# A change to a kernel

A Trainium2 kernel in raw Bass. Each change is traced through the code before it is run; then its result is given, and at the end why.

## The inputs

The reference program's inputs, by name, type and shape:

~~~text
L0_attn_hidden_states: float32 [4, 512, 512]
L0_attn_Wq: float32 [512, 2048]
L0_attn_Wk: float32 [512, 2048]
L0_attn_Wv: float32 [512, 2048]
L0_attn_Wo: float32 [2048, 512]
L0_attn_bo: float32 [512]
L0_ffn_gate_w: float32 [8, 512]
L0_ffn_gate_proj_w: float32 [8, 256, 512]
L0_ffn_up_proj_w: float32 [8, 256, 512]
L0_ffn_down_proj_w: float32 [8, 512, 256]
L0_c: float32 [4, 512]
L0_wmod: float32 [512, 3072]
L1_attn_W_in: float32 [1024, 512]
L1_attn_W_out: float32 [512, 1024]
L1_attn_A_theta: float32 [2, 512, 16]
L1_attn_B_real: float32 [2, 512, 16]
L1_attn_B_imag: float32 [2, 512, 16]
L1_attn_C_real: float32 [2, 512, 16]
L1_attn_C_imag: float32 [2, 512, 16]
L1_attn_norm_w: float32 [512]
L1_ffn_w_gate: float32 [512, 2048]
L1_ffn_w_up: float32 [512, 2048]
L1_ffn_w_down: float32 [2048, 512]
L1_c: float32 [4, 512]
L1_wmod: float32 [512, 3072]
~~~

## The kernel

This version passes the check below. Parts that the changes do not touch are left out, as marked.

~~~python
from contextlib import ExitStack
import concourse.bass as bass
from concourse import mybir
F32 = mybir.dt.float32
F32R = mybir.dt.float32r
BF16 = mybir.dt.bfloat16
I32 = mybir.dt.int32
U32 = mybir.dt.uint32
ALU = mybir.AluOpType
ACT = mybir.ActivationFunctionType
AX_X = mybir.AxisListType.X
P = 128
NB = 4
S = 512
H = 512
NT = S // P
NC = H // P
GA = 8
GE = 8
GD = 4
HD = 64
VW = 2 * HD + 2
# ... lines 23 to 26 left out
HI, LO = 0, 1
# ... lines 28 to 31 left out
NSA, NSB, NSD = 4, 4, 6
BASE_B = NSA * GA
# ... lines 34 to 51 left out
def tail_of(stage, g, b):
    if b > 0:
        return (stage, g, b - 1) if stage != "C" else None
    if isinstance(g, int) and g == 0:
        return {"A": None, "B": ("A", GA - 1, 3), "C": ("B", GE - 1, 3), "D": None}[stage]
    return stage, g - 1, 3
def plan_ring():
    at, n = {("ln", 0, 0): 0, ("ln", 0, 1): NT}, 2 * NT
    for stage, groups in (("A", GA), ("B", GE), ("C", 1), ("D", GD)):
# ... lines 61 to 76 left out
RING = plan_ring()
# ... lines 78 to 105 left out
def build(nc, x_in, wa, wbe, wdn, winout, coef, cT, wmod0, wmod1, gwT, bo, norm_w, out, rows_d):
    with ExitStack() as ctx:
        def sb(name, shape, dt=F32):
            return ctx.enter_context(nc.sbuf_tensor(name, shape, dt))
        def sem(name):
            return ctx.enter_context(nc.semaphore(name))
        x = sb("x", [P, NB * NT, H])
        hT = sb("hT", [P, 2, NC, NB * S], F32R)
        stage = sb("stage", [P, 2, 1024])
        tmp = sb("tmp", [P, 2, S])
        row = sb("row", [P, 2, H])
        xn = sb("xn", [P, NT, H])
        ident = sb("ident", [P, P])
        modc = sb("modc", [P, 4, 2, NC, NB])
        scT = sb("scT", [P, 2, NC, NB])
        cTs = sb("cTs", [P, 2, NC, NB])
        kcoef = sb("kcoef", [P, 8])
# ... lines 123 to 146 left out
        (W1a, mstage) = shared([lambda a: a("W1a", [P, 4096], F32R), lambda a: a("mstage", [P, 4, 1024])])
        hold1 = sb("hold1", [P, 4096])
        W1b = sb("W1b", [P, 4096], F32R)
        (W2, (prow, ptmp)) = shared([lambda a: a("W2", [P, 4096], F32R),
                                     lambda a: (a("prow", [NB, 6, H]), a("ptmp", [NB, 2, H]))])
# ... lines 152 to 171 left out
        M = W1b[:, :].rearrange("p (s c n) -> p s c n", s=2, c=NC)
# ... lines 173 to 175 left out
        bank = [ctx.enter_context(nc.psum_tensor(f"bank{i}", [P, 512], F32)) for i in range(8)]
        TAIL = bank[2:4]
        YB = [0, 1, 4, 5, 6, 7]
# ... lines 179 to 187 left out
        col_done = sem("mod_columns_done")
# ... lines 189 to 198 left out
        split_hi = sem("split_hi")
        split_done = sem("split_done")
        row_full = [sem(f"row_full{i}") for i in range(2)]
        crow_full = [sem(f"crow_full{i}") for i in range(3)]
        ring_full = sem("ring_full")
        ring_read = sem("ring_read")
        ring_done = sem("ring_done")
        ln_chain = sem("ln_chain")
# ... lines 207 to 213 stand in the diff
        kvmm = sem("a_kv_accumulated")
        kvb_hi = sem("a_kvb_hi")
        kvb_lo = sem("a_kvb_lo")
        nn_full = sem("a_norm_num_full")
        r_max = sem("a_norm_clipped")
        r_rec = sem("a_norm_inverted")
        o_num = sem("a_out_normalised")
        o_hi = sem("a_out_hi")
        o_lo = sem("a_out_lo")
        bo_add = sem("a_bias_added")
        bg_full = sem("b_gate_full")
        bu_full = sem("b_up_full")
# ... lines 226 to 230 left out
        m_loaded = [sem(f"m_loaded{i}") for i in range(4)]
        m_scaled = sem("m_scaled")
# ... lines 233 to 243 left out
        du_full = sem("d_up_full")
# ... lines 245 to 254 left out
        def _(sp):
# ... lines 256 to 264 left out
            def raw(n, j, src, size):
                if not (isinstance(n, int) and n < 2):
                    sp.wait_ge(split_done, n - 1)
                sp.dma_start(stage[:, j % 2, 0:size], src).then_inc(stage_full[j % 2], 16)
# ... lines 269 to 301 left out
            def m_load(n):
                if n >= 4:
                    sp.wait_ge(m_used, n - 3)
                else:
                    sp.wait_ge(pj_full, 6 * NB * GA)
# ... lines 307 to 343 left out
        def _(pe):
# ... lines 345 to 359 left out
            def ln_transposes(k, b):
                n0 = RING[("ln", k, b)]
                pe.wait_ge(xn_ready, ln_index(k, b) + 1)
                for c in range(NC):
                    o = ring_slot(n0 + c, (n0 + c) % 2)
                    for t in range(NT):
                        last = pe.transpose(o[:, t * P:(t + 1) * P], xn[:, t, c * P:(c + 1) * P], ident[:, :])
# ... lines 367 to 369 left out
            def router(b):
# ... lines 371 to 374 left out
                for t in range(NT):
                    for c in range(NC):
                        last = mm3(o[:, t * 8:(t + 1) * 8], hcol(c, b, t), lambda s, c=c: gw[:, s, c, :],
# ... lines 378 to 386 left out
            def pro():
                pe.wait_ge(silu_c, 1)
                cols, rows = COL_KIND, ROW_PART
                for n in range(12):
# ... lines 391 to 393 left out
                    if kind in cols:
                        k, sc = 2 * layer + cols[kind] // 2, cols[kind] % 2
                        o = bank[0 if k == 0 else 1]
                        for m in range(NC):
                            at = ((k % 4) * 2 + sc) * 16 + m * NB
                            for c in range(NC):
                                last = pe.matmul(o[:, at:at + NB], w[:, c, m * P:(m + 1) * P],
# ... lines 401 to 413 left out
            def tail_a(g, b, n0):
# ... lines 415 to 418 left out
                for t in range(NT):
                    o = ring_slot(n0 + t, par_of("A", g, b, t))
                    for c in range(2):
                        last = mm3(o[:, :], lambda h, c=c: ot[:, h, c, t * P:(t + 1) * P],
                                   lambda h, c=c: wo[:, h, c, :], c == 0, c == 1)
                    last.then_inc(ring_full, 1)
            def tails(stage_, g, b):
# ... lines 426 to 428 left out
                n0 = ring_before(stage_, g, b)
                {"A": tail_a, "B": tail_b, "D": tail_d}[tail[0]](tail[1], tail[2], n0)
            def step_a(g, b):
# ... lines 432 to 439 left out
                def accumulate(t):
# ... lines 441 to 443 left out
                    for pair in range(2):
                        last = mm3(bank[4][:, pair * VW:(pair + 1) * VW],
# ... lines 446 to 449 left out
                for t in range(NT):
                    if not (first and b == 0 and t < 2):
                        pe.wait_ge(pj_lo, s * 6 + (t - 1))
                    for c in range(NC):
                        last = mm3(bank[t % 2][:, :], hcol(c, b, t), lambda h, c=c: wkv[:, h, c, :],
# ... lines 455 to 460 left out
                for pair in range(2):
                    pe.wait_ge(pj_lo, s * 6 + (3 + pair))
                    for c in range(NC):
                        last = mm3(bank[pair][:, :], lambda h, c=c: wq[:, h, c, pair * P:(pair + 1) * P],
# ... lines 465 to 476 left out
            def tail_b(e, b, n0):
# ... lines 478 to 481 left out
                for t in range(NT):
                    o = ring_slot(n0 + t, par_of("B", e, b, t))
                    for i in range(2):
                        last = mm3(o[:, :], lambda h, i=i: ab[:, h, i, t * P:(t + 1) * P],
                                   lambda h, i=i: Wd[:, h, i, :], i == 0, i == 1)
                    last.then_inc(ring_full, 1)
            def step_b(e, b):
# ... lines 489 to 492 left out
                for i in range(2):
# ... lines 494 to 500 left out
                    for u, o, full in ((0, bank[i], bg_full), (1, bank[4 + i], bu_full)):
                        for c in range(NC):
                            last = mm3(o[:, :], lambda h, c=c: gu[:, i, h, u, c, :], hrow(c, b),
# ... lines 504 to 507 left out
                if first:
                    for n in range(4 * b, 4 * b + 4):
                        half, ic = n // 8, n % 8
                        pe.wait_ge(m_scaled, n + 1)
                        if n == 0:
                            pe.wait_ge(o_lo, 2 * NB * GA)
                        if n == 8:
                            pe.wait_ge(m_lo, 2)
                        for j in range(2):
                            m = 2 * half + j
                            last = pe.matmul(bank[6 + j][:, :], mstage[:, n % 4, m * P:(m + 1) * P],
                                             mstage[:, n % 4, 512:1024], start=ic == 0, stop=ic == 7)
                        last.then_inc(m_used, 1)
            def step_c(b):
                need_h(2, b)
                if b == 0:
                    pe.wait_ge(m_lo, 4)
                    pe.wait_ge(b_p, 2 * NB * GE)
                tails("C", 0, b)
                for t in range(NT):
# ... lines 528 to 530 left out
                    for c in range(NC):
                        last = mm3(bank[YB[n % 6]][:, :], hcol(c, b, t), lambda h, c=c: M[:, h, c, :],
                                   c == 0, c == NC - 1)
                    last.then_inc(y_full, 1)
                extras("C", 0, b)
            def tail_d(g, b, n0):
                s = g * NB + b
                pe.wait_ge(d_lo, s * 4 + 4)
                if b == 0:
                    pe.wait_ge(split_done, g * NSD + (BASE_D + 6))
                for t in range(NT):
                    o = ring_slot(n0 + t, par_of("D", g, b, t))
                    for r in range(4):
                        last = mm3(o[:, :], lambda h, r=r: ad[:, r, h, t * P:(t + 1) * P],
                                   lambda h, r=r: wdd[:, h, r, :], r == 0, r == 3)
                    last.then_inc(ring_full, 1)
            def step_d(g, b):
# ... lines 548 to 553 left out
                for r in range(4):
                    if b == 0:
                        pe.wait_ge(split_done, g * NSD + (BASE_D + r + 1))
                    if not (first and b == 0 and r < 2):
                        pe.wait_ge(d_h, s * 4 + (r - 1))
                    for u, o, full in ((0, bank[r % 2], dg_full), (1, bank[4 + r % 2], du_full)):
                        for c in range(NC):
                            last = mm3(o[:, :], lambda h, c=c: gud[r // 2][:, r % 2, h, u, c, :], hrow(c, b),
                                       c == 0, c == NC - 1)
                        last.then_inc(full, 1)
# ... lines 564 to 569 left out
        def _(act):
            def load_row(stage_, g, b):
                kind = {"A": R_GA0, "B": R_GB0, "D": R_GB1}[stage_]
                if stage_ == "A" and isinstance(g, int) and g == 0:
                    if b == 0:
                        act.wait_ge(rows_stored, 16)
                    if b >= 2:
                        act.wait_ge(ring_read, RING[("tail", "A", 0, b - 2)] + NT)
                elif isinstance(g, int) and g == 0 and b < 2:
                    prev = {"B": ("A", GA - 1), "D": ("B", GE - 1)}[stage_]
                    act.wait_ge(ring_read, RING[("tail", *prev, b + 2)] + NT)
                elif b >= 2:
                    act.wait_ge(ring_read, ring_at(stage_, g, b - 2) + NT)
                elif isinstance(g, int):
                    act.wait_ge(ring_read, RING[("tail", stage_, g - 1, b + 2)] + NT)
                else:
                    act.wait_ge(ring_read, g * (NB * NT) + (RING[("tail", stage_, 0, b + 2)] - NB * NT + NT))
                act.dma_start(row[:, b % 2, :], rows_d[kind, b, :].partition_broadcast(P)) \
                    .then_inc(row_full[b % 2], 16)
            def wsplit(count, j, dst, size):
                act.wait_ge(stage_full[j % 2], count)
                act.activation(dst, stage[:, j % 2, 0:size], ACT.Copy).then_inc(split_hi, 1)
            def split_a(g, j):
                dst = (W1a[:, 0:1024], W1a[:, 1024:2048], W1b[:, 0:1024], W1b[:, 2048:3072])[j]
                wsplit(g * 32 + 16 * (j // 2 + 1), j, dst, 1024)
            def split_b(e, j):
                dst = (W2[:, 0:1024], W2[:, 2048:3072], Wd[:, HI, 0, :], Wd[:, HI, 1, :])[j]
                wsplit(e * 32 + (8 * BASE_B + 16 * (j // 2 + 1)), j, dst, (1024, 1024, 512, 512)[j])
            def split_d(g, j):
                w = (W1a, W1a, W1b, W1b)[j] if j < 4 else None
                dst = w[:, (j % 2) * 2048:(j % 2) * 2048 + 1024] if j < 4 else \
                    W2[:, (j - 4) * 1024:(j - 3) * 1024]
# ... lines 602 to 610 stand in the diff
                act.activation(pe8[:, :, :], lg[:, :, :], ACT.Exp).then_inc(rt_exp, 1)
            def extras(stage_, g, b):
                ln = layernorms(stage_, g, b)
# ... lines 614 to 618 left out
            def pro():
# ... lines 620 to 624 left out
                for j in range(2):
                    split_a(0, j)
                ln_out(0, 0)
                split_a(0, 2)
                split_a(0, 3)
# ... lines 630 to 636 stand in the diff
                    .then_inc(crow_full[which], 16)
            def ln_c_rows(stage_, g, b):
                ln = layernorms(stage_, g, b)
# ... lines 640 to 648 stand in the diff
                    if not (first and b == 0 and t < 2):
                        act.wait_ge(kvmm, s * 4 + (t - 1))
                    act.activation(kt[:, t % 2, HI, :], bank[t % 2][:, 0:256], ACT.Relu)
# ... lines 652 to 658 stand in the diff
                    act.activation(qt[:, HI, pair, :], bank[pair][:, :], ACT.Relu).then_inc(pj_hi, 1)
                act.wait_ge(kvmm, s * 4 + 4)
                if first and b == 0:
                    act.wait_ge(aconst, 1)
                kv = bank[4][:, 0:2 * VW].rearrange("p (a n) -> p a n", a=2)
# ... lines 664 to 697 stand in the diff
                    act.wait_ge(b_p, s * 2 + (i + 1))
                    act.activation(ab[:, HI, i, :], pr[:, i, :], ACT.Copy).then_inc(b_hi, 1)
# ... lines 700 to 710 stand in the diff
                    for j in range(2):
                        m = (b - 1) + j
                        act.wait_ge(m_used, 8 * (m // 2 + 1))
                        act.activation(M[:, HI, m, :], bank[6 + j][:, :], ACT.Copy).then_inc(m_hi, 1)
# ... lines 715 to 731 left out
            def step_d(g, b):
# ... lines 733 to 735 left out
                if first and b == 0:
                    act.wait_ge(y_full, NT * NB)
                    split_d(0, 2)
                    split_d(0, 3)
                for r in range(4):
                    act.wait_ge(dg_full, s * 4 + (r + 1))
                    if first and b == 0 and r == 0:
                        act.wait_ge(ring_done, RING[("tail", "B", GE - 1, 3)] + NT)
# ... lines 744 to 749 stand in the diff
                for r in range(4):
                    if r == 0:
                        act.wait_ge(d_h, s * 4 + 4)
                        if ln:
                            act.wait_ge(ring_full, RING[("ln", *ln)] + NC)
# ... lines 755 to 757 left out
                if tail_of("D", g, b):
                    act.wait_ge(ring_full, ring_before("D", g, b) + NT)
                if first and b == 0:
                    act.wait_ge(c_add, NT * NB)
                for r in range(4):
                    act.wait_ge(d_sp, s * NSP + (NSP - 3 + r))
                    act.activation(ad[:, r, HI, :], hh[:, r, :], ACT.Copy).then_inc(d_hi, 1)
# ... lines 765 to 774 stand in the diff
            def link(ins, sem_, count):
                ins.then_inc(sem_, 1)
                dve.wait_ge(sem_, count)
            chain = {"ln": 0, "p": 0, "rt": 0}
# ... lines 779 to 785 stand in the diff
            def inv_sqrt():
                seq(dve.tensor_scalar(rstd[:, :].bitcast(I32), ve[:, :].bitcast(I32), -0.5, MAGIC,
                                      ALU.mult, ALU.add), "ln")
                for _ in range(3):
                    seq(dve.tensor_tensor(na[:, :], ve[:, :], rstd[:, :], ALU.mult), "ln")
# ... lines 791 to 794 left out
            def ln_stats(k, b, t):
                if t == 0:
# ... lines 797 to 800 left out
                    else:
                        prev = {1: ("A", GA - 1), 2: ("B", GE - 1)}[k]
                        dve.wait_ge(ring_done, RING[("tail", *prev, b)] + NT)
                seq(dve.bn_stats(st6[:, t, :], x[:, b * NT + t, :]), "ln")
                seq(dve.bn_aggr(mv[:, t, :], st6[:, t, :]), "ln")
            def ln_apply(k, b):
                seq(dve.tensor_scalar(ve[:, :], mv[:, :, 1], EPS, None, ALU.add), "ln")
# ... lines 808 to 838 stand in the diff
                dve.tensor_tensor(lg[:, :, :], lg[:, :, :], m4[:, 0, :].unsqueeze(2).to_broadcast([P, NT, 8]),
                                  ALU.subtract).then_inc(rt_sub, 1)
                dve.wait_ge(rt_exp, b + 1)
                seq(dve.tensor_reduce(m4[:, 0, :], pe8[:, :, :], AX_X, ALU.add), "rt")
                seq(dve.reciprocal(m4[:, 1, :], m4[:, 0, :]), "rt")
                seq(dve.tensor_tensor(pe8[:, :, :], pe8[:, :, :], m4[:, 1, :].unsqueeze(2).to_broadcast([P, NT, 8]),
# ... lines 845 to 852 left out
                seq(dve.reciprocal(m4[:, 1, :], m4[:, 0, :]), "rt")
                seq(dve.tensor_tensor(sel[:, 0, :, :], sel[:, 0, :, :], sel[:, 1, :, :], ALU.add), "rt")
                seq(dve.tensor_tensor(pe8[:, :, :], pe8[:, :, :], m4[:, 1, :].unsqueeze(2).to_broadcast([P, NT, 8]),
                                      ALU.mult), "rt")
                seq(dve.tensor_tensor(rw[:, b * NT:(b + 1) * NT, :], pe8[:, :, :], sel[:, 0, :, :], ALU.mult), "rt")
# ... lines 858 to 864 stand in the diff
            def pro():
                for e in range(8):
# ... lines 867 to 877 left out
                def columns(n, k, sc):
# ... lines 879 to 881 left out
                    dve.tensor_scalar(modc[:, k, sc, :, :], src, float(sc), None, ALU.add).then_inc(col_done, 1)
                columns(2, 0, 0)
                columns(2, 0, 1)
                def fetch(i, dst):
                    dve.wait_ge(rowp_full, i + 1)
                    ins = dve.tensor_copy(dst, bank[6 + i % 2][0:NB, :])
                    link(ins, rowp_done, i + 1)
                def gate(v, dst, done=None):
# ... lines 890 to 892 left out
                    ins = dve.scalar_tensor_tensor(out=dst, in0=ptmp[:, 1, :], scalar=-1.0, in1=v,
                                                   op0=ALU.add, op1=ALU.mult)
                    if done:
                        ins.then_inc(done, 1)
# ... lines 897 to 915 left out
                    columns(8, k, sc)
                dve.wait_ge(col_full, 8)
# ... lines 918 to 928 stand in the diff
                    ln_stats(*ln, t)
                    if t == NT - 1:
                        ln_apply(*ln)
            def tail_evac(stage_, g, b, t):
                tail = tail_of(stage_, g, b) if stage_ != "end" else ("D", GD - 1, 3)
                if tail is None:
                    return
                n0 = ring_before(stage_, g, b) if stage_ != "end" else RING[("tail", "D", GD - 1, 3)]
                ts, tg, tb = tail
                key = RING[("tail", ts, tg if isinstance(tg, int) else 1, tb)]
                par = (key + t) % 2
# ... lines 940 to 946 stand in the diff
                                             op0=ALU.mult, op1=ALU.mult).then_inc(ring_read, 1)
                elif ts == "A" and isinstance(tg, int) and tg == GA - 1:
                    if t == 0 and tb == 0:
                        dve.wait_ge(bo_loaded, 16)
                    link(dve.tensor_tensor(tmp[:, par, :], TAIL[par][:, :], bor[:, :], ALU.add),
                         bo_add, tb * NT + t + 1)
                    dve.tensor_tensor(tmp[:, par, :], tmp[:, par, :], row[:, tb % 2, :], ALU.mult) \
                        .then_inc(ring_read, 1)
# ... lines 955 to 960 stand in the diff
                    dve.wait_ge(pj_hi, s * 6 + (t + 1))
                    dve.scalar_tensor_tensor(out=kt[:, t % 2, LO, :], in0=bank[t % 2][:, 0:256], scalar=0.0,
                                             in1=kt[:, t % 2, HI, :].bitcast(F32), op0=ALU.max, op1=ALU.subtract)
# ... lines 964 to 975 stand in the diff
                    q = slice(lo, lo + HD)
                    dve.tensor_tensor(kvb[q, LO, :, 0, q], kv[q, :, q], kvb[q, HI, :, 0, q].bitcast(F32),
                                      ALU.subtract)
                    last = dve.tensor_tensor(kvb[q, LO, :, 1, q], kv[q, :, P:P + 1].to_broadcast([HD, 2, HD]),
                                             kvb[q, HI, :, 1, q].bitcast(F32), ALU.subtract)
                last.then_inc(kvb_lo, 1)
                for t in range(NT):
# ... lines 983 to 1015 stand in the diff
                        link(dve.tensor_copy(rwe[:, :], rw[:, :, bass.ds(e, 1)].rearrange("p t a -> p (t a)")),
                             rwe_done, e)
                for i in range(2):
                    dve.wait_ge(b_hi, s * 2 + (i + 1))
                    dve.tensor_tensor(ab[:, LO, i, :], pr[:, i, :], ab[:, HI, i, :].bitcast(F32),
                                      ALU.subtract).then_inc(b_lo, 1)
# ... lines 1022 to 1031 stand in the diff
                            dve.wait_ge(m_hi, m + 1)
                            dve.tensor_tensor(M[:, LO, m, :], bank[6 + j][:, :], M[:, HI, m, :].bitcast(F32),
                                              ALU.subtract).then_inc(m_lo, 1)
            def step_c(b):
# ... lines 1036 to 1042 left out
                seq(dve.tensor_scalar(ve[:, :], ssum[:, :], 1.0 / H, EPS_RMS, ALU.mult, ALU.add), "ln")
                inv_sqrt()
                dve.wait_ge(crow_full[2], 16 * (b + 1))
                for t in range(NT):
                    n = NT * b + t
                    if n >= 2:
                        dve.wait_ge(c_add, n - 1)
# ... lines 1050 to 1056 stand in the diff
                    dve.wait_ge(du_full, s * 4 + (r + 1))
                    dve.wait_ge(d_silu, s * 4 + (r + 1))
                    dve.tensor_tensor(hh[:, r, :], hh[:, r, :], bank[4 + r % 2][:, :], ALU.mult).then_inc(d_h, 1)
                    early("D", g, b, r)
                done = [0]
                def op(ins):
                    done[0] += 1
                    ins.then_inc(d_sp, 1)
# ... lines 1065 to 1106 left out
            def epi():
                for t in range(NT):
                    tail_evac("end", GD - 1, 3, t)
            walk(dve, pro, step_a, step_b, step_c, step_d, epi)
        @block.gpsimd
        def _(pool):
            def lo_part(dst, src, hi):
# ... lines 1114 to 1119 stand in the diff
                off = (2048, 2048, 1024, 1024)[j]
# ... lines 1121 to 1130 stand in the diff
                    w, at = (W1a, W1a, W1b, W1b)[j], (j % 2) * 2048
                    wsplit(n, j, w[:, at + 1024:at + 2048], w[:, at:at + 1024], 1024)
                else:
                    at = (j - 4) * 1024
                    wsplit(n, j, W2[:, 2048 + at:2048 + at + 1024], W2[:, at:at + 1024], 1024)
            def ln_out(k, b):
                n0 = RING[("ln", k, b)]
                for c in range(NC):
                    pool.wait_ge(h_hi, ln_index(k, b) * NC + c + 1)
# ... lines 1140 to 1152 stand in the diff
                    ln_out(*ln)
                rt = routed(stage_, g, b)
                if rt is not None:
                    n = RING[("rt", rt)]
                    pool.wait_ge(ring_read, n + 1)
                    pool.tensor_copy(lg[:, :, :], tmp[:, n % 2, 0:NT * 8].rearrange("p (t e) -> p t e", t=NT)) \
                        .then_inc(ring_done, 1)
            def add_tail(tail, n0):
                ts, tg, tb = tail
                key = RING[("tail", ts, tg if isinstance(tg, int) else 1, tb)]
                for t in range(NT):
                    pool.wait_ge(ring_read, n0 + t + 1)
                    xt = x[:, tb * NT + t, :]
                    pool.tensor_tensor(xt, xt, tmp[:, (key + t) % 2, :], ALU.add).then_inc(ring_done, 1)
# ... lines 1167 to 1170 left out
            def pro():
# ... lines 1172 to 1178 left out
                pool.tensor_copy(gw[:, HI, :, :], gwr[:, :, :]).then_inc(gw_hi_s, 1)
                pool.wait_ge(gw_hi_s, 1)
                lo_part(gw[:, LO, :, :], gwr[:, :, :], gw[:, HI, :, :]).then_inc(gw_ready, 1)
                split_a(0, 0)
                split_a(0, 1)
                ln_out(0, 0)
                split_a(0, 2)
# ... lines 1186 to 1210 stand in the diff
                if b < 2:
                    split_d(0, b)
                for t in range(NT):
                    n = NT * b + t
                    pool.wait_ge(y_read, n + 1)
                    xt = x[:, NT * b + t, :]
                    pool.tensor_tensor(xt, xt, ct[:, n % 2, :], ALU.add).then_inc(c_add, 1)
                extras("C", 0, b)
            def step_d(g, b):
                s = g * NB + b
# ... lines 1221 to 1226 stand in the diff
                    ln_out(*ln)
                for r in range(4):
                    pool.wait_ge(d_hi, s * 4 + (r + 1))
                    lo_part(ad[:, r, LO, :], hh[:, r, :], ad[:, r, HI, :]).then_inc(d_lo, 1)
# ... lines 1231 to 1239 stand in the diff
def kernel(**inputs):
    import numpy as np
    import concourse.bacc as bacc
# ... lines 1243 to 1248 left out
    kv = np.concatenate([wk, wv], axis=3).transpose(2, 0, 1, 3).reshape(GA, P, 2, 1024)
# ... lines 1250 to 1280 left out
~~~

## The check

Each version is built for the chip and then run in the instruction-level simulator with its race detector on. The run must end, and the outputs must be finite and agree with the reference within bounds. A version can fail by a data race, a semaphore race, a deadlock, NaN or inf, wrong values, a read of memory that it has not written, or a refusal by the build. The simulator fills memory that was never written with NaN and refuses most reads of bytes that still belong to an earlier tile. The race detector takes semaphore waits and drains, with what follows from them, as order. Queue order serves between TensorE's matmuls and transposes, except in the row-tile case below; on another engine it does not order a compute instruction's write after an earlier compute instruction's read, whatever the distance. It also counts as data races, when nothing orders them, two engines on one PSUM bank and 32-partition quadrant, reads included; two matmuls from different row tiles of one tiling mode into one bank and quadrant; and two Pool instructions in which different Q7 cores both read or both write the same 16 partitions, the cores being counted from each operand's start partition. A wait on an engine's compute instruction covers its earlier compute instructions. Most reads of SBUF or PSUM bytes last written under another tensor's name are refused, padding included.

## Change 1, to the kernel above

~~~diff
--- before.py
+++ after.py
@@ -207,7 +207,8 @@
         xn_ready = sem("xn_ready")
         h_hi = sem("h_hi")
         pq_mul = sem("pq_mul")
-        pq_chain = sem("pq_chain")
+        pq_sum = sem("pq_sum")
+        pq_add = sem("pq_added")
         pj_full = sem("a_proj_full")
         pj_hi = sem("a_proj_hi")
         pj_lo = sem("a_proj_lo")
@@ -602,9 +603,20 @@
                 wsplit(g * 48 + (8 * BASE_D + 16 * (j // 2 + 1)), j, dst, 1024)
             def ln_out(k, b):
                 n0 = RING[("ln", k, b)]
+                if k < 2:
+                    act.wait_ge(col_done, (2, 8)[k])
+                if n0 > 0:
+                    act.wait_ge(ring_read, n0)
                 for c in range(NC):
-                    act.wait_ge(ring_read, n0 + c + 1)
-                    act.activation(hT[:, HI, c, b * S:(b + 1) * S], tmp[:, (n0 + c) % 2, :], ACT.Copy) \
+                    n = n0 + c
+                    act.wait_ge(ring_full, n + 1)
+                    if n >= 2:
+                        act.wait_ge(ring_done, n - 1)
+                    act.activation(tmp[:, n % 2, :], TAIL[n % 2][:, :], ACT.Identity,
+                                   scale=modc[:, k, 1, c, b:b + 1], bias=modc[:, k, 0, c, b:b + 1]) \
+                        .then_inc(ring_read, 1)
+                    act.wait_ge(ring_read, n + 1)
+                    act.activation(hT[:, HI, c, b * S:(b + 1) * S], tmp[:, n % 2, :], ACT.Copy) \
                         .then_inc(h_hi, 1)
             def router(b):
                 act.wait_ge(rt_sub, b + 1)
@@ -630,7 +642,7 @@
                 ln_out(0, 1)
             def crows(which, b):
                 if b > 0 and which < 2:
-                    act.wait_ge(pq_chain, 8 * b)
+                    act.wait_ge(pq_sum, NT * b)
                 elif b > 0:
                     act.wait_ge(y_read, NT * b)
                 act.dma_start(crow[:, which, :], rows_d[R_P1 + which, b, :].partition_broadcast(P)) \
@@ -640,9 +652,13 @@
                 if ln and ln[0] == 2:
                     crows(0, ln[1])
                     crows(1, ln[1])
+            def out_hi(s, pair):
+                act.wait_ge(o_num, s * 2 + (pair - 1))
+                act.activation(ot[:, HI, pair, :], bank[6 + pair][:, :], ACT.Copy).then_inc(o_hi, 1)
             def step_a(g, b):
                 s = g * NB + b
                 first = isinstance(g, int) and g == 0
+                last = isinstance(g, int) and g == GA - 1
                 load_row("A", g, b)
                 for t in range(NT):
                     act.wait_ge(pj_full, s * 6 + (t + 1))
@@ -652,7 +668,12 @@
                     act.activation(vt[:, t % 2, HI, :, 0:P],
                                    bank[t % 2][:, 256:512].rearrange("p (a n) -> p a n", a=2), ACT.Copy) \
                         .then_inc(pj_hi, 1)
+                if b == 3 and not last:
+                    split_a(g + 1, 0)
+                    split_a(g + 1, 1)
                 for pair in range(2):
+                    if tail_of("A", g, b):
+                        out_hi(s, pair)
                     act.wait_ge(pj_full, s * 6 + (5 + pair))
                     if pair == 0 and not (first and b == 0):
                         act.wait_ge(nn_full, s * 4)
@@ -664,34 +685,34 @@
                 for lo in (0, HD):
                     q = slice(lo, lo + HD)
                     act.activation(kvb[q, HI, :, 0, q], kv[q, :, q], ACT.Copy)
-                    last = act.activation(kvb[q, HI, :, 1, q], kv[q, :, P:P + 1].to_broadcast([HD, 2, HD]), ACT.Copy)
-                last.then_inc(kvb_hi, 1)
+                    ins = act.activation(kvb[q, HI, :, 1, q], kv[q, :, P:P + 1].to_broadcast([HD, 2, HD]), ACT.Copy)
+                ins.then_inc(kvb_hi, 1)
+                if b == 3:
+                    if last:
+                        split_b(0, 0)
+                        split_b(0, 1)
+                    else:
+                        split_a(g + 1, 2)
                 if b == 0 and not first:
                     act.wait_ge(ring_full, ring_before("A", g, b) + NT)
                     split_a(g, 3)
-                for pair in range(2):
-                    act.wait_ge(o_num, s * 2 + (pair + 1))
-                    act.activation(ot[:, HI, pair, :], bank[6 + pair][:, :], ACT.Copy).then_inc(o_hi, 1)
-                if b == 3:
-                    act.wait_ge(pj_full, s * 6 + 6)
-                    if isinstance(g, int) and g == GA - 1:
-                        split_b(0, 0)
-                        split_b(0, 1)
-                    else:
-                        for j in range(3):
-                            split_a(g + 1, j)
                 extras("A", g, b)
             def step_b(e, b):
                 s = e * NB + b
                 first = isinstance(e, int) and e == 0
                 load_row("B", e, b)
                 if first and b == 0:
-                    act.wait_ge(o_lo, 2 * NB * GA)
+                    for pair in range(2):
+                        out_hi(NB * GA, pair)
+                    act.wait_ge(kvmm, NT * NB * GA)
                 for i in range(2):
                     act.wait_ge(bg_full, s * 2 + (i + 1))
                     if not (first and b == 0):
                         act.wait_ge(b_p, s * 2 + (i - 1))
                     act.activation(sg[:, i, :], bank[i][:, :], ACT.Silu).then_inc(b_silu, 1)
+                    if b == 3 and not (isinstance(e, int) and e == GE - 1):
+                        act.wait_ge(bu_full, s * 2 + (i + 1))
+                        split_b(e + 1, i)
                 if tail_of("B", e, b):
                     act.wait_ge(ring_full, ring_before("B", e, b) + NT)
                 for i in range(2):
@@ -700,11 +721,6 @@
                 if b == 0:
                     split_b(e, 2)
                     split_b(e, 3)
-                if b == 3:
-                    act.wait_ge(bu_full, s * 2 + 2)
-                    if not (isinstance(e, int) and e == GE - 1):
-                        split_b(e + 1, 0)
-                        split_b(e + 1, 1)
                 ln_c_rows("B", e, b)
                 extras("B", e, b)
                 if first and b in (1, 3):
@@ -744,6 +760,9 @@
                     if not (first and b == 0):
                         act.wait_ge(d_lo, s * 4 + (r - 3))
                     act.activation(hh[:, r, :], bank[r % 2][:, :], ACT.Silu).then_inc(d_silu, 1)
+                    if b == 3 and not (isinstance(g, int) and g == GD - 1):
+                        act.wait_ge(du_full, s * 4 + (r + 1))
+                        split_d(g + 1, r)
                 ln = layernorms("D", g, b)
                 if ln:
                     ln_out(*ln)
@@ -765,10 +784,6 @@
                 if b == 0:
                     split_d(g, 4)
                     split_d(g, 5)
-                if b == 3 and not (isinstance(g, int) and g == GD - 1):
-                    act.wait_ge(du_full, s * 4 + 4)
-                    for j in range(4):
-                        split_d(g + 1, j)
             walk(act, pro, step_a, step_b, step_c, step_d, lambda: None)
         @block.vector
         def _(dve):
@@ -779,7 +794,9 @@
             def seq(ins, which):
                 chain[which] += 1
                 link(ins, {"ln": ln_chain, "p": pchain, "rt": rt_chain}[which], chain[which])
-            def take(n, par):
+            def take(n, par, after_act=False):
+                if after_act:
+                    dve.wait_ge(ring_read, n)
                 dve.wait_ge(ring_full, n + 1)
                 if not (isinstance(n, int) and n < 2):
                     dve.wait_ge(ring_done, n - 1)
@@ -808,31 +825,26 @@
                 inv_sqrt()
                 n = ln_index(k, b)
                 if k == 2 and b > 0:
-                    dve.wait_ge(pq_chain, 8 * b)
+                    dve.wait_ge(pq_add, NT * b)
                 if k == 3 and b == 0:
-                    dve.wait_ge(pq_chain, 8 * NB)
+                    dve.wait_ge(pq_add, NT * NB)
                 for t in range(NT):
                     last = dve.tensor_scalar(xn[:, t, :], x[:, b * NT + t, :], mv[:, t, 0:1], rstd[:, t:t + 1],
                                              ALU.subtract, ALU.mult)
                 last.then_inc(xn_ready, 1)
-            def ln_evac(k, b):
-                n0 = RING[("ln", k, b)]
-                if k == 0:
-                    dve.wait_ge(col_done, 2)
-                elif k == 1:
-                    dve.wait_ge(col_done, 8)
-                for c in range(NC):
-                    n = n0 + c
-                    take(n, n % 2)
-                    dve.tensor_scalar(tmp[:, n % 2, :], TAIL[n % 2][:, :], modc[:, k, 1, c, b:b + 1],
-                                      modc[:, k, 0, c, b:b + 1], ALU.mult, ALU.add).then_inc(ring_read, 1)
+            def ln_gated(k, b):
                 if k == 2:
+                    dve.wait_ge(ring_full, RING[("ln", k, b)] + NC)
                     dve.wait_ge(crow_full[0], 16 * (b + 1))
+                    dve.wait_ge(crow_full[1], 16 * (b + 1))
                     for t in range(NT):
                         dve.tensor_tensor(xn[:, t, :], xn[:, t, :], crow[:, 0, :], ALU.mult).then_inc(pq_mul, 1)
+                    for t in range(NT):
+                        dve.wait_ge(pq_mul, NT * b + t + 1)
+                        dve.tensor_tensor(xn[:, t, :], xn[:, t, :], crow[:, 1, :], ALU.add).then_inc(pq_sum, 1)
             def router(b):
                 n = RING[("rt", b)]
-                take(n, n % 2)
+                take(n, n % 2, True)
                 dve.tensor_copy(tmp[:, n % 2, 0:NT * 8], TAIL[n % 2][:, 0:NT * 8]).then_inc(ring_read, 1)
                 dve.wait_ge(ring_done, n + 1)
                 seq(dve.tensor_reduce(m4[:, 0, :], lg[:, :, :], AX_X, ALU.max), "rt")
@@ -858,7 +870,7 @@
             def late(stage_, g, b):
                 ln = layernorms(stage_, g, b)
                 if ln:
-                    ln_evac(*ln)
+                    ln_gated(*ln)
                 rt = routed(stage_, g, b)
                 if rt is not None:
                     router(rt)
@@ -918,11 +930,9 @@
                 dve.memset(kvb[:, :, :, :, :].bitcast(F32), 0.0)
                 dve.memset(vt[:, :, HI, :, P:VW].bitcast(F32), 1.0)
                 dve.memset(vt[:, :, LO, :, P:VW].bitcast(F32), 0.0).then_inc(aconst, 1)
-                ln_evac(0, 0)
                 for t in range(NT):
                     ln_stats(0, 1, t)
                 ln_apply(0, 1)
-                ln_evac(0, 1)
             def early(stage_, g, b, t):
                 ln = layernorms(stage_, g, b)
                 if ln:
@@ -940,7 +950,7 @@
                 if t == 0:
                     rn0 = {"A": 0, "B": NB * GA, "D": NB * (GA + GE)}[ts]
                     dve.wait_ge(row_full[tb % 2], tg * 32 + (8 * rn0 + 16 * (tb // 2 + 1)))
-                take(n0 + t, par)
+                take(n0 + t, par, t == 0)
                 if ts == "B":
                     dve.scalar_tensor_tensor(out=tmp[:, par, :], in0=TAIL[par][:, :],
                                              scalar=rwe[:, tb * NT + t:tb * NT + t + 1], in1=row[:, tb % 2, :],
@@ -955,6 +965,18 @@
                 else:
                     dve.tensor_tensor(tmp[:, par, :], TAIL[par][:, :], row[:, tb % 2, :], ALU.mult) \
                         .then_inc(ring_read, 1)
+            def invert(s, pair):
+                dve.wait_ge(r_max, s * 2 + (pair - 1))
+                dve.reciprocal(rr[:, pair, :], rr[:, pair, :]).then_inc(r_rec, 1)
+            def normalise(s, pair):
+                dve.wait_ge(nn_full, s * 4 + (pair - 1))
+                dve.wait_ge(r_rec, s * 2 + (pair - 1))
+                dve.tensor_tensor(bank[6 + pair][:, :], bank[6 + pair][:, :], rr[:, pair, :], ALU.mult) \
+                    .then_inc(o_num, 1)
+            def out_lo(s, pair):
+                dve.wait_ge(o_hi, s * 2 + (pair - 1))
+                dve.tensor_tensor(ot[:, LO, pair, :], bank[6 + pair][:, :],
+                                  ot[:, HI, pair, :].bitcast(F32), ALU.subtract).then_inc(o_lo, 1)
             def step_a(g, b):
                 s = g * NB + b
                 for t in range(NT):
@@ -964,12 +986,16 @@
                     dve.tensor_tensor(vt[:, t % 2, LO, :, 0:P],
                                       bank[t % 2][:, 256:512].rearrange("p (a n) -> p a n", a=2),
                                       vt[:, t % 2, HI, :, 0:P].bitcast(F32), ALU.subtract).then_inc(pj_lo, 1)
+                    if tail_of("A", g, b):
+                        (invert if t < 2 else normalise)(s, t % 2)
                     early("A", g, b, t)
                 for pair in range(2):
                     dve.wait_ge(pj_hi, s * 6 + (5 + pair))
                     dve.scalar_tensor_tensor(out=qt[:, LO, pair, :], in0=bank[pair][:, :], scalar=0.0,
                                              in1=qt[:, HI, pair, :].bitcast(F32), op0=ALU.max,
                                              op1=ALU.subtract).then_inc(pj_lo, 1)
+                    if tail_of("A", g, b):
+                        out_lo(s, pair)
                 dve.wait_ge(kvb_hi, s + 1)
                 kv = bank[4][:, 0:2 * VW].rearrange("p (a n) -> p a n", a=2)
                 for lo in (0, HD):
@@ -983,33 +1009,44 @@
                     tail_evac("A", g, b, t)
                 for pair in range(2):
                     dve.wait_ge(nn_full, s * 4 + (pair + 1))
+                    if tail_of("A", g, b):
+                        dve.wait_ge(o_num, s * 2)
                     dve.tensor_scalar(rr[:, pair, :], bank[(5, 4)[pair]][:, :], 1e-6, None, ALU.max) \
                         .then_inc(r_max, 1)
-                for pair in range(2):
-                    dve.wait_ge(r_max, s * 2 + (pair + 1))
-                    dve.reciprocal(rr[:, pair, :], rr[:, pair, :]).then_inc(r_rec, 1)
-                for pair in range(2):
-                    dve.wait_ge(nn_full, s * 4 + (pair + 3))
-                    dve.wait_ge(r_rec, s * 2 + (pair + 1))
-                    dve.tensor_tensor(bank[6 + pair][:, :], bank[6 + pair][:, :], rr[:, pair, :], ALU.mult) \
-                        .then_inc(o_num, 1)
-                for pair in range(2):
-                    dve.wait_ge(o_hi, s * 2 + (pair + 1))
-                    dve.tensor_tensor(ot[:, LO, pair, :], bank[6 + pair][:, :],
-                                      ot[:, HI, pair, :].bitcast(F32), ALU.subtract).then_inc(o_lo, 1)
+                if isinstance(g, int) and g == GA - 1 and b == 3:
+                    split_b(0, 0)
+                    split_b(0, 1)
                 late("A", g, b)
+            def split_b(e, i):
+                n = e * NSB + (BASE_B + i)
+                dve.wait_ge(split_hi, n + 1)
+                dve.wait_ge(split_done, n)
+                dve.tensor_tensor(W2[:, i * 2048 + 1024:(i + 1) * 2048], stage[:, i, :],
+                                  W2[:, i * 2048:i * 2048 + 1024].bitcast(F32), ALU.subtract) \
+                    .then_inc(split_done, 1)
             def step_b(e, b):
                 s = e * NB + b
+                if isinstance(e, int) and e == 0 and b == 0:
+                    for part in (invert, normalise, out_lo):
+                        for pair in range(2):
+                            part(NB * GA, pair)
                 for i in range(2):
                     dve.wait_ge(bu_full, s * 2 + (i + 1))
                     dve.wait_ge(b_silu, s * 2 + (i + 1))
                     if not (isinstance(e, int) and e == 0 and b == 0):
                         dve.wait_ge(b_lo, s * 2 + (i - 1))
                     dve.tensor_tensor(pr[:, i, :], sg[:, i, :], bank[4 + i][:, :], ALU.mult).then_inc(b_p, 1)
+                    if b == 3 and not (isinstance(e, int) and e == GE - 1):
+                        split_b(e + 1, i)
                     early("B", e, b, 2 * i)
                     early("B", e, b, 2 * i + 1)
                 for t in range(NT):
                     tail_evac("B", e, b, t)
+                if isinstance(e, int) and e == 0:
+                    for n in range(4 * b, 4 * b + 4):
+                        dve.wait_ge(m_loaded[n % 4], 16 * (n // 4 + 1))
+                        dve.tensor_scalar(mstage[:, n % 4, 512:1024], mstage[:, n % 4, 512:1024],
+                                          kcoef[:, n % 8:n % 8 + 1], None, ALU.mult).then_inc(m_scaled, 1)
                 if b == 0:
                     if not (isinstance(e, int) and e == 0):
                         dve.wait_ge(ring_read, ring_before("B", e, b) + NT)
@@ -1022,10 +1059,6 @@
                 late("B", e, b)
                 if isinstance(e, int) and e == 0:
                     seq(dve.tensor_copy(rwe[:, b * NT:(b + 1) * NT], rw[:, b * NT:(b + 1) * NT, 0]), "rt")
-                    for n in range(4 * b, 4 * b + 4):
-                        dve.wait_ge(m_loaded[n % 4], 16 * (n // 4 + 1))
-                        dve.tensor_scalar(mstage[:, n % 4, 512:1024], mstage[:, n % 4, 512:1024],
-                                          kcoef[:, n % 8:n % 8 + 1], None, ALU.mult).then_inc(m_scaled, 1)
                     if b in (1, 3):
                         for j in range(2):
                             m = (b - 1) + j
@@ -1050,7 +1083,7 @@
                     dve.scalar_tensor_tensor(out=ct[:, n % 2, :], in0=bank[YB[n % 6]][:, :],
                                              scalar=rstd[:, t:t + 1], in1=crow[:, 2, :], op0=ALU.mult,
                                              op1=ALU.mult).then_inc(y_read, 1)
-                ln_evac(*ln)
+                ln_gated(*ln)
             def step_d(g, b):
                 s = g * NB + b
                 for r in range(4):
@@ -1114,6 +1147,8 @@
                 return pool.tensor_tensor(dst, src, hi.bitcast(F32), ALU.subtract)
             def wsplit(n, j, lo, hi, size):
                 pool.wait_ge(split_hi, n + 1)
+                if not (isinstance(n, int) and n == 0):
+                    pool.wait_ge(split_done, n)
                 lo_part(lo, stage[:, j % 2, 0:size], hi).then_inc(split_done, 1)
             def split_a(g, j):
                 w, at = ((W1a, 0), (W1a, 1024), (W1b, 0), (W1b, 2048))[j]
@@ -1121,10 +1156,7 @@
                 wsplit(g * NSA + j, j, w[:, at + off:at + off + 1024], w[:, at:at + 1024], 1024)
             def split_b(e, j):
                 n = e * NSB + (BASE_B + j)
-                if j < 2:
-                    wsplit(n, j, W2[:, j * 2048 + 1024:(j + 1) * 2048], W2[:, j * 2048:j * 2048 + 1024], 1024)
-                else:
-                    wsplit(n, j, Wd[:, LO, j - 2, :], Wd[:, HI, j - 2, :], 512)
+                wsplit(n, j, Wd[:, LO, j - 2, :], Wd[:, HI, j - 2, :], 512)
             def split_d(g, j):
                 n = g * NSD + (BASE_D + j)
                 if j < 4:
@@ -1140,13 +1172,10 @@
                     hs = slice(b * S, (b + 1) * S)
                     lo_part(hT[:, LO, c, hs], tmp[:, (n0 + c) % 2, :], hT[:, HI, c, hs]).then_inc(ring_done, 1)
                 if k == 2:
-                    pool.wait_ge(crow_full[1], 16 * (b + 1))
                     for t in range(NT):
-                        pool.wait_ge(pq_mul, NT * b + t + 1)
-                        pool.tensor_tensor(xn[:, t, :], xn[:, t, :], crow[:, 1, :], ALU.add).then_inc(pq_chain, 1)
-                        pool.wait_ge(pq_chain, 8 * b + 2 * t + 1)
+                        pool.wait_ge(pq_sum, NT * b + t + 1)
                         xt = x[:, b * NT + t, :]
-                        pool.tensor_tensor(xt, xt, xn[:, t, :], ALU.add).then_inc(pq_chain, 1)
+                        pool.tensor_tensor(xt, xt, xn[:, t, :], ALU.add).then_inc(pq_add, 1)
             def extras(stage_, g, b):
                 ln = layernorms(stage_, g, b)
                 if ln:
@@ -1186,25 +1215,18 @@
                 split_a(0, 3)
                 ln_out(0, 1)
             def step_a(g, b):
+                if b == 3 and not (isinstance(g, int) and g == GA - 1):
+                    for j in range(3):
+                        split_a(g + 1, j)
                 tails("A", g, b)
                 if b == 0 and not (isinstance(g, int) and g == 0):
                     split_a(g, 3)
-                if b == 3:
-                    if isinstance(g, int) and g == GA - 1:
-                        split_b(0, 0)
-                        split_b(0, 1)
-                    else:
-                        for j in range(3):
-                            split_a(g + 1, j)
                 extras("A", g, b)
             def step_b(e, b):
                 tails("B", e, b)
                 if b == 0:
                     split_b(e, 2)
                     split_b(e, 3)
-                if b == 3 and not (isinstance(e, int) and e == GE - 1):
-                    split_b(e + 1, 0)
-                    split_b(e + 1, 1)
                 extras("B", e, b)
             def step_c(b):
                 tails("C", 0, b)
@@ -1221,6 +1243,9 @@
                 if isinstance(g, int) and g == 0 and b == 0:
                     split_d(0, 2)
                     split_d(0, 3)
+                if b == 3 and not (isinstance(g, int) and g == GD - 1):
+                    for j in range(4):
+                        split_d(g + 1, j)
                 ln = layernorms("D", g, b)
                 tails("D", g, b)
                 if ln:
@@ -1231,9 +1256,6 @@
                 if b == 0:
                     split_d(g, 4)
                     split_d(g, 5)
-                if b == 3 and not (isinstance(g, int) and g == GD - 1):
-                    for j in range(4):
-                        split_d(g + 1, j)
             def epi():
                 add_tail(("D", GD - 1, 3), RING[("tail", "D", GD - 1, 3)])
             walk(pool, pro, step_a, step_b, step_c, step_d, epi)
~~~

### Trace

1. The diff in order.
- Semaphores: `pq_chain` splits into `pq_sum` and `pq_add`.
- ACT `ln_out`: now evacuates `TAIL` into `tmp`, increments `ring_read`, then writes hT HI.
- ACT `crows`: waits `pq_sum`.
- ACT `out_hi`: moved one step later, and the A, B and D splits move earlier.
- ACT `step_b` first trip: `o_lo` is replaced by the two `out_hi` and `kvmm` 128.
- DVE `take`: gains `after_act`.
- DVE `ln_evac`: becomes `ln_gated` (k = 2 only); both `ln_evac` calls leave `pro`.
- DVE `invert`, `normalise`, `out_lo`: moved one step later.
- DVE: takes over `split_b` j = 0, 1; the `m_scaled` loop moves up.
- Pool: `wsplit` waits `split_done`, the splits are reordered, and only the x add of the gated rows remains.

2. Do the delayed counts fit? For step s they serve s-1. `r_max` of (s-1, pair) is 2(s-1)+pair+1 = 2s+pair-1, which is `s * 2 + (pair - 1)`. `nn_full` numerator is 4(s-1)+pair+3 = 4s+pair-1, which matches. `o_num`, `o_hi` and `r_rec` match likewise. At s = 0 `tail_of("A", 0, 0)` is None, so nothing runs. At s = 32 `step_b` drains the last one: 63 and 64 for pairs 0 and 1. The overwrite of `rr` waits `o_num` 2s, which is the last `normalise`. Counts agree.

3. Does `split_done` become a semaphore race with two writers? n = 32: DVE waits `split_hi` 33 and `split_done` 32, then increments to 33. n = 33 follows the same way. Pool's n = 34 waits `split_done` 34, the DVE's second increment. For e = 1, n = 36 waits 36, Pool's j = 3. Every increment is ordered behind the one before; closed.

4. Are weights overwritten under a matmul? `split_a(g+1, 0)` and `(g+1, 1)` on ACT follow `pj_full` s*6+4, so the four kv projections are complete. j = 2 follows s*6+6. B waits `bu_full` s*2+(i+1), after both uses of `gu[:, i]`. D waits `du_full` s*4+(r+1), after `gud[r//2][:, r%2]`. Closed.

5. Can Pool's early splits hang? At `step_a(g, 3)` Pool waits for ACT's j = 2, which sits after `kvb_hi`, which needs `kvmm` and the projections. DVE's `tail_evac` for that step comes after `kvb_lo`, and its first `take` needs `ring_done` only up to n0-1, already given by earlier steps. No printed line ahead of `kvb_hi` needs Pool's adds of this step. No cycle shows. Where PE calls `tails` in `step_a` is among left-out lines.

6. Is `ring_read` ordered with ACT and DVE both incrementing? ACT waits `ring_read` n0 before its first increment, when n0 > 0. DVE's first entry of a tail or router waits `ring_read` n through `after_act`. ln(0,0): n = 0..3 give 1..4; ln(0,1) waits 4 and gives 5..8. For `tmp`, entry n waits `ring_done` n-1, behind Pool's read of n-2 and, through `h_hi`, ACT's own read. `modc` is covered by `col_done` 2 or 8. Scale and bias are fp32 [P, 1] operands, which ScalarE takes per the Trainium skill's "ScalarE: Activation LUTs". Closed.

7. Which waits left with `ln_evac`? Its `take(n, n % 2)` contained `dve.wait_ge(ring_full, n + 1)` for c = 0..3. That also told the DVE that the transposes had read `xn`. `xn` is one buffer, `sb("xn", [P, NT, H])`, and `ln_apply` writes all of it with only `pq_add` waits for k = 2 and 3. Who now orders the next `ln_apply` behind the previous transposes?
- ln(0,2) in `step_a(0,0)`: DVE first waits `pj_hi`, which ACT issues after `ln_out(0, 1)` and its `ring_full` 8. Covered.
- ln(1,b+1): `pj_hi` or `b_silu` comes from ACT after the previous `ln_out`. Covered.
- ln(2,b): `ln_gated` keeps a `ring_full` wait, and `pq_add` covers the adds. Covered.
- ln(3,0) waits `pq_add` 16; the waits of later ones are partly left out.

8. The prologue remains. Old order: memsets, `ln_evac(0, 0)`, `ln_stats(0, 1, t)`, `ln_apply(0, 1)`. New order: memsets, then stats, then `ln_apply(0, 1)`. Nothing in between waits on PE. PE's `ln_transposes(0, 0)` reads `xn[:, t, c * P:(c + 1) * P]` for c = 0..3, into two TAIL slots.

9. Could an earlier DVE wait cover these reads, such as `col_full` 8 or `rowp_full`, if the transposes sat inside PE's modulation loop? PE's call in `pro` is left out, so the passing code is used to place it. There `ring_read` 1 came only from the DVE's `ln_evac(0, 0)`, after `dve.wait_ge(col_full, 8)` and the fetches. The c = 2 transpose reuses c = 0's slot and so must follow `ring_read` 1. Had it preceded a matmul on which those DVE waits depend, PE and DVE would have blocked each other. So c = 2 and 3 come after everything the DVE awaits before that point, and none of those waits covers them.

10. Could the waits after that point cover them? `seq` waits only for the DVE's own `ln_chain`. `ln_stats` with k = 0, t = 0 has left-out lines; the printed siblings concern x (`ring_done` of the tail that last changed x), not `xn`. `ln_apply(0, 1)` has no other wait. ACT now takes `ring_full` 1..4, but the DVE takes no ACT signal before writing `xn`.

11. Trip by trip: DVE raises `xn_ready` to 1; PE transposes c = 0, 1, then pauses for ACT's `ring_read` 1. DVE, freed from evacuation, computes statistics and writes `xn[:, 0..3, :]` for b = 1. PE's c = 2, 3 reads of b = 0's rows are unordered with that write. "Trainium Architecture — The Big Picture" says that engines run in parallel and synchronise only through semaphores. The detector reports the pair whichever side wins; if DVE wins, hT for b = 0 also takes rows of b = 1.

12. Forecast: the counts, `ring_read`, `split_done` and the weight splits close on printed waits. The removed `ring_full` wait in the DVE prologue leaves a write of `xn` unordered after PE reads, early in the run and on every schedule. A data race should be met first; wrong values would only follow from it. The remaining doubt is a left-out wait in `ln_stats`.

Verdict before the run: it fails with a data race (chance of passing: 8 in 100).

### Result

The version failed with a data race.

~~~text
RaceCondition: Single-core race (core 0)
WRITE(xn) without proper synchronization with prior op READ(xn) which is PE instruction #153, but this WRITE is only synchronized with PE instructions through #152.
Prior Instruction I-508 :  PE Matmult wait:S[xn_ready]>=1 out=[dt.float32@bank2_set:[[512, 128], [1, 128]]] in=[dt.float32@ident_set:[[128, 128], [1, 128]], dt.float32@xn_set:[[2048, 128], [1, 128]]] start_tensor_calc=True stop_tensor_calc=True is_transpose=True tile_size=(128, 128) tile_position=(0, 0) 
Current Instruction I-8218 : DVE TensorScalarPtr wait:S[ln_chain]>=38 out=[dt.float32@xn_set:[[2048, 128], [1, 512]]] in=[dt.float32@x_set+2048:[[8192, 128], [1, 512]], dt.float32@mv_set:[[8, 128], [1, 1]], dt.float32@rstd_set:[[4, 128], [1, 1]]] op0=AluOpType.subtract reverse0=False op1=AluOpType.mult reverse1=False apply_transpose=False is_tensor_scalar_addr=False is_scalar_tensor_tensor=False is_tensor_tensor_scan=False negate_second_output=False 
~~~

## Trying a fix

Steps 8 to 11 found it: PE #153 is I-508, the first transpose behind `xn_ready`; DVE I-8218, the t = 0 write of `ln_apply(0, 1)`, covers PE through #152. The DVE needs `ring_full` 4. Step 7's k = 3 gap is mended alike, in `ln_gated`.

~~~diff
--- before.py
+++ after.py
@@ -834,6 +834,6 @@
                 last.then_inc(xn_ready, 1)
             def ln_gated(k, b):
+                dve.wait_ge(ring_full, RING[("ln", k, b)] + NC)
                 if k == 2:
-                    dve.wait_ge(ring_full, RING[("ln", k, b)] + NC)
                     dve.wait_ge(crow_full[0], 16 * (b + 1))
                     dve.wait_ge(crow_full[1], 16 * (b + 1))
@@ -933,4 +933,5 @@
                 for t in range(NT):
                     ln_stats(0, 1, t)
+                ln_gated(0, 0)
                 ln_apply(0, 1)
             def early(stage_, g, b, t):
~~~

`ring_full` 4 marks the last transpose of ln(0,0), so every PE read precedes the write. The wait needs ACT's first evacuations, which depend on `col_done` 2; that is not behind this DVE point. The old `ln_evac` waited for at least as much at the `late` and `step_c` calls, so no cycle is expected. The larger risk is a second fault among the delayed output steps or moved splits, where left-out lines matter. Chance of passing: 69 in 100.

The patched version passed the check.

The pass confirms the repair in the simulator; the patched version was not run on a chip. Both hunks act together in the prologue, where the DVE can no longer write `xn` until PE's transposes of ln(0,0) have read it; ACT's evacuation of the last entries may still run beside that write, but it reads `TAIL` and not `xn`. For k = 1, which step 7 found covered, the moved wait adds more order than needed. The "k = 3 gap" is a guess: step 7 calls those waits "partly left out", and no run tested that case alone.

## Why change 1 failed

`xn` holds one batch, and a write needs semaphore order after another engine's read: that rule comes from the check. Before the change, `take` inside `ln_evac(0, 0)` supplied it, ahead of `ln_apply(0, 1)`. The architecture page of the Trainium skill calls unsynced access to the same memory a real hazard. A chip could transpose batch 1's rows as batch 0's; whether timing would expose it is not run.

The trace in hindsight. The forecast was right. Step 7 decided it by listing the wait that left with `take`; steps 8 to 10 narrowed it to `ln_apply(0, 1)`. Step 11's "PE's c = 2, 3 reads" is narrower than the fault: the reported read is that of c = 0, t = 0. Step 9 inferred the order of PE's prologue from the passing code, and `ring_slot` is left out; the message agrees with its result. The failing run settles the doubt in step 12: no left-out wait in `ln_stats` covers the reported read. Steps 4 and 5 also lean on left-out weight views and `tails` calls; the patched version changes none of that code and passed, which supports them in the simulator.

To carry over. When evacuation of a matmul or transpose result moves to another engine, check whether the old engine's wait for that result also protected its next overwrite of the operand, here the single `xn` buffer.
